# A change to a kernel

A Trainium2 kernel in raw Bass. Each change is traced through the code before it is run; then its result is given, and at the end why.

## The inputs

From the reference program:

~~~python
kernel_name = 'mk_audio_tower_d1_tok_audfeat512_r4_846b75'
~~~

The reference program's inputs, by name, type and shape:

~~~text
x: float32 [64, 125, 32]
L0_tok_W: float32 [128, 512]
L0_tok_b: float32 [128]
L0_attn_Wq: float32 [128, 128]
L0_attn_bq: float32 [128]
L0_attn_Wk: float32 [128, 128]
L0_attn_bk: float32 [128]
L0_attn_Wv: float32 [128, 128]
L0_attn_bv: float32 [128]
L0_attn_Wo: float32 [128, 128]
L0_attn_bo: float32 [128]
L0_attn_gamma: float32 [128]
L0_attn_beta: float32 [128]
L0_ffn_rc_w1: float32 [128, 128, 3]
L0_ffn_rc_b1: float32 [128]
L0_ffn_rc_w2: float32 [10, 128, 3]
L0_ffn_rc_b2: float32 [10]
L0_ffn_sh_w1: float32 [512, 128, 9]
L0_ffn_sh_b1: float32 [512]
L0_ffn_sh_w2: float32 [128, 512, 1]
L0_ffn_sh_b2: float32 [128]
L0_ffn_e_w1: float32 [10, 128, 512]
L0_ffn_e_b1: float32 [10, 512]
L0_ffn_e_w2: float32 [10, 512, 128]
L0_ffn_e_b2: float32 [10, 128]
L0_ffn_ln_g: float32 [128]
L0_ffn_ln_b: float32 [128]
~~~

## The kernel

This version passes the check below.

~~~python
from collections import namedtuple
from contextlib import ExitStack
import numpy as np
import concourse.bass as bass
from concourse import mybir
F32 = mybir.dt.float32
F32R = mybir.dt.float32r
ALU = mybir.AluOpType
ACT = mybir.ActivationFunctionType
AX = mybir.AxisListType
P = 128
B, LX, FEATS = 64, 125, 32
STRIDE, PATCH = 8, 16
T = 1 + (LX - PATCH) // STRIDE
N = B * T
NT = N // P
D = 128
KP = PATCH * FEATS // P
JX = 2 * (T - 1) + KP
H, DH = 8, 16
R = H * T
EPS = 1e-5
NEG = -1e30
E, DHID = 10, 512
HC = DHID // P
KSH, KRC = 9, 3
HALVES = [(0, 512), (512, N)]
X_PARTS = [(0, 2 * 4 + 1), (2 * 4 + 1, JX // 2)]
TILES = [range(0, 4), range(4, NT)]
TILE_RANGE = [slice(0, 4), slice(4, NT)]
G4 = 4
NG = B // G4
C_BQ, C_BK, C_BV, C_RC1 = range(4)
C_SH1 = 4
C_E1 = C_SH1 + HC
C_SH2 = C_E1 + E * HC
C_E2 = C_SH2 + 1
C_N = C_E2 + E
R_TOK, R_BO, R_GAMMA, R_BETA, R_RC2, R_LNG, R_LNB = range(7)
R_N = 7
NC1 = 2
FIRST_HALF = 1
LAST = (FIRST_HALF, 1 - FIRST_HALF)
NSHARED_FIRST = 5
KQ = H + 3 * DH
VCOLS = 32 + DH
Job = namedtuple("Job", "expert half chunk width")
Unit = namedtuple("Unit", "expert half last")
def plan_jobs():
    def chunks(e, hf):
        return [Job(e, hf, c, HALVES[hf][1] - HALVES[hf][0]) for c in range(HC)]
    shared = chunks(None, 0) + chunks(None, 1)
    jobs, rest = shared[:NSHARED_FIRST], shared[NSHARED_FIRST:]
    for e in range(E):
        for hf in (FIRST_HALF, 1 - FIRST_HALF):
            jobs += chunks(e, hf)
            if rest and hf != FIRST_HALF:
                jobs.append(rest.pop(0))
    return jobs
JOBS = plan_jobs()
NJ = len(JOBS)
UNITS = [Unit(j.expert, j.half, n) for n, j in enumerate(JOBS) if j.chunk == HC - 1]
NUP, UP0 = 4, 2
NHID, NTT = 6, 3
NRAW, NWE, NGB = 4, 5, 4
LAG = 4
END_LAG = LAG + 1
LX_JOB, GT_STEP = 1, 2
NET = 4
QKV_BANK = [(4, 5), (6, 7), (0, 1)]
SPLITS = {0: (1,), 1: (2,), 2: (3,), 3: (4,)}
def last_job(e):
    return max(n for n, j in enumerate(JOBS) if j.expert == e)
def last_unit(e):
    return max(n for n, u in enumerate(UNITS) if u.expert == e)
for _e in range(NWE, E):
    SPLITS[last_job(_e - NWE) + LAG + 2] = (_e,)
GATES = {last_job(_e - NGB) + END_LAG + 2: (_e,) for _e in range(NGB, E)}
def dve_low(j):
    return j % 2 == 1
def lows(j, dve):
    return sum(dve_low(n) == dve for n in range(j + 1))
def unit_of(j):
    return next(n for n, u in enumerate(UNITS) if (u.expert, u.half) == (JOBS[j].expert, JOBS[j].half))
def parity(u):
    return sum(x.expert is not None for x in UNITS[:u]) % 2
def before(u):
    same = [n for n in range(u) if UNITS[n].expert is not None]
    return same[-2] if len(same) >= 2 else None
def ending(step):
    return [n for n, u in enumerate(UNITS) if u.last == step - END_LAG]
def conv_pieces(taps, half):
    lo, hi = HALVES[half]
    mid = taps // 2
    out = []
    for tap in [mid] + [k for k in range(taps) if k != mid]:
        d = (tap - mid) * B
        a, b = max(lo, -d), min(hi, N - d)
        if a < b:
            out.append((tap, a, b, a + d))
    return out
def build(nc, xT, wtok, wqkvo, wrc1, wrc2, wsh1, wsh2, we1, we2, cols, rows, qmask, kmask, ident, tri, out):
    with ExitStack() as ctx:
        def sb(name, shape, dt=F32, scope=ctx):
            return scope.enter_context(nc.sbuf_tensor(name, shape, dt))
        sems = {}
        def S(name):
            if name not in sems:
                sems[name] = ctx.enter_context(nc.semaphore(name))
            return sems[name]
        xT_s = sb("xT_s", [P, 2, JX // 2, B])
        wtok_s = sb("wtok_s", [P, KP, D])
        wqkvo_s = sb("wqkvo_s", [P, 4, D])
        wrc2_s = sb("wrc2_s", [P, KRC, E])
        wrc1_s = sb("wrc1_s", [P, KRC, D])
        wrc1_h = sb("wrc1_h", [P, KRC, D], F32R)
        wrc1_l = sb("wrc1_l", [P, KRC, D], F32R)
        raw = sb("raw", [P, KSH * DHID])
        wsh1_h = sb("wsh1_h", [P, KSH, DHID], F32R)
        wsh1_l = sb("wsh1_l", [P, KSH, DHID], F32R)
        wsh2_s = sb("wsh2_s", [P, HC, D])
        wsh2_h = sb("wsh2_h", [P, HC, D], F32R)
        wsh2_l = sb("wsh2_l", [P, HC, D], F32R)
        cols_s = sb("cols_s", [P, C_N])
        hcol = sb("hcol", [P, HC])
        rows_s = sb("rows_s", [P, R_N, D])
        ident_s = sb("ident_s", [P, P])
        tri_s = sb("tri_s", [P, E, E])
        rawr = raw[:].rearrange("p (s n) -> p s n", n=KSH * DHID // NRAW)[:, :, 0:2 * DHID]
        raw9 = raw[:].rearrange("p (k n) -> p k n", k=KSH)
        h = sb("h", [P, NT, D])
        x1 = sb("x1", [P, NT, D])
        x1bo = sb("x1bo", [P, NT, D])
        hbeta = sb("hbeta", [P, NT, D])
        xnT = sb("xnT", [P, N])
        cT = sb("cT", [P, N])
        xh = sb("xh", [P, N], F32R)
        xl = sb("xl", [P, N], F32R)
        o, on, rT, h2 = x1bo, x1, xnT, h
        zT = x1bo[:].rearrange("p i d -> p (i d)")
        yt = [t[:].rearrange("p i d -> p (i d)")[:, 0:512] for t in (x1, hbeta)]
        gatesT = cT[0:E, :]
        spare = xT_s[:].rearrange("p a j b -> p (a j b)")
        x3 = spare[:, 0:NT * D].rearrange("p (i d) -> p i d", d=D)
        z = spare[:, NT * D:2 * NT * D].rearrange("p (i d) -> p i d", d=D)
        stats = sb("stats", [P, 4, NT, 6])
        mv = sb("mv", [P, 4, NT, 2])
        veps = sb("veps", [P, 4, NT])
        rstd = sb("rstd", [P, 4, NT])
        mhalf = sb("mhalf", [P, NT])
        b2c = sb("b2c", [P, E])
        mx = sb("mx", [R, B])
        nmx = sb("nmx", [R, B], F32R)
        ones_f = sb("ones_f", [R, B])
        ones_r = sb("ones_r", [R, B], F32R)
        qm_f = sb("qm_f", [H, R])
        km_f = sb("km_f", [H, R])
        att = ExitStack()
        QR = sb("QR", [KQ + 1, R, B], F32R, att)
        qk = sb("qk", [P, 4, N], F32R, att)
        vT = sb("vT", [P, N], F32, att)
        KR = sb("KR", [KQ + 1, R, B], F32R, att)
        VR = sb("VR", [R, VCOLS, B], F32, att)
        ET = qk[0:R].bitcast(F32).rearrange("p n (j r) -> p n j r", r=R)[:, :, 0:G4]
        rden = sb("rden", [DH, 2, G4 * R], F32, att)
        att.close()
        ctx_rows = ExitStack()
        CR = sb("CR", [DH, R, B], F32, ctx_rows)
        ctx_rows.close()
        WE_h = sb("WE_h", [P, NWE, 2 * DHID], F32R)
        WE_l = sb("WE_l", [P, NWE, 2 * DHID], F32R)
        Gb = sb("Gb", [P, NGB, N])
        rr = sb("rr", [P, 2, 512])
        ex = sb("ex", [P, 2, 512])
        tt = sb("tt", [P, NTT, 512])
        hh = sb("hh", [P, NHID, NC1 + 512], F32R)
        hl = sb("hl", [P, NHID, NC1 + 512], F32R)
        L = sb("L", [P, NT, E])
        m1 = sb("m1", [P, NT])
        Ld = sb("Ld", [P, NT, E])
        Lx = sb("Lx", [P, NT, E])
        gt, eq = (Gb[:, k, 0:NT * E * E].rearrange("p (i e f) -> p i e f", i=NT, e=E) for k in range(2))
        rank = sb("rank", [P, NT, E])
        gates = sb("gates", [P, NT, E])
        den = sb("den", [P, NT])
        v_dram = nc.dram_tensor("v_feat", (D, N), F32, kind="Internal").ap()
        qk_dram = nc.dram_tensor("qk_feat", (4, D, N), F32, kind="Internal").ap()
        g_dram = nc.dram_tensor("gates_feat", (E, N), F32, kind="Internal").ap()
        ps = [ctx.enter_context(nc.psum_tensor(f"bank{i}", [P, 512], F32)) for i in range(8)]
        block = ctx.enter_context(nc.Block())
        def tiles3(ap, n):
            return ap[:, 0:n * D].rearrange("p (i d) -> p i d", d=D)
        @block.sync
        def _(sp):
            for dst, src in ((qm_f, qmask), (km_f, kmask)):
                sp.dma_start(dst[:], src).then_inc(S("ld_mask"), 16)
            for k, (a, b) in enumerate(X_PARTS):
                sp.dma_start(xT_s[:, :, a:b], xT[:, :, a:b]).then_inc(S(f"ld_x{k}"), 16)
                if k == 0:
                    sp.dma_start(wtok_s[:], wtok).then_inc(S("ld_tok"), 16)
            for dst, src in ((rows_s, rows), (ident_s, ident), (cols_s, cols), (tri_s, tri)):
                sp.dma_start(dst[:], src).then_inc(S("ld_cst"), 16)
            sp.dma_start(wqkvo_s[:], wqkvo).then_inc(S("ld_qkvo"), 16)
            for k in range(3):
                sp.dma_start(raw9[:, 3 * k:3 * k + 3, :], wsh1[:, 3 * k:3 * k + 3, :]).then_inc(S("ld_sh1"), 16)
            sp.dma_start(wsh2_s[:], wsh2).then_inc(S("ld_sh2"), 16)
            sp.dma_start(wrc1_s[:], wrc1).then_inc(S("ld_rc"), 16)
            sp.dma_start(wrc2_s[:], wrc2).then_inc(S("ld_rc"), 16)
            for n, made in ((0, "qkh_done"), (2, "qkh_done"), (1, "qkl_done"), (3, "qkl_done")):
                sp.wait_ge(S(made), 2 * (n // 2 + 1))
                sp.dma_start(qk_dram[n], qk[:, n, :].bitcast(F32)).then_inc(S(f"qk_out{n}"), 16)
            for dst, k, n in ((QR, 0, 0), (QR, 1, 0), (KR, 0, 2), (KR, 2, 2), (QR, 2, 1), (KR, 1, 3)):
                sp.wait_ge(S(f"qk_out{n}"), 16)
                a = H + k * DH
                sp.dma_start(dst[a:a + DH].bitcast(F32).rearrange("e (c l) b -> e c (l b)", c=H),
                             qk_dram[n].rearrange("(c e) n -> e c n", e=DH)).then_inc(S("rows_in"), 16)
            sp.wait_ge(S("v_done"), 2)
            sp.dma_start(v_dram, vT[:]).then_inc(S("v_out"), 16)
            sp.wait_ge(S("ones_done"), 1)
            sp.dma_start(KR[KQ:KQ + 1, :, :].bitcast(F32), ones_r[:].bitcast(F32)).then_inc(S("ones_in"), 16)
            sp.wait_ge(S("v_out"), 16)
            for c in range(H):
                sp.dma_start(VR[c * T:(c + 1) * T, 0:DH, :],
                             v_dram[c * DH:(c + 1) * DH, :].rearrange("e (l b) -> l e b", b=B)).then_inc(S("v_in"), 16)
            for k in range(2):
                sp.wait_ge(S("nmx_done"), k + 1)
                bs = slice(k * B // 2, (k + 1) * B // 2)
                sp.dma_start(QR[KQ:KQ + 1, :, bs].bitcast(F32), nmx[:, bs].bitcast(F32)).then_inc(S(f"mrow_in{k}"), 16)
            def load_expert(e):
                if e >= NRAW:
                    sp.wait_ge(S("we_l_done"), e - NRAW + 1)
                    sp.wait_ge(S("we_h_done"), e - NRAW + 1)
                sp.dma_start(rawr[:, e % NRAW, 0:DHID], we1[:, e, :]).then_inc(S(f"ld_e{e % NRAW}"), 16)
                sp.dma_start(rawr[:, e % NRAW, DHID:2 * DHID], we2[:, e].rearrange("p c d -> p (c d)")).then_inc(S(f"ld_e{e % NRAW}"), 16)
            sp.wait_ge(S("sh1_split"), 1)
            for e in range(NRAW):
                load_expert(e)
            sp.wait_ge(S("ctx_done"), NG)
            for c in range(0, H, 2):
                sp.dma_start(cT[c * DH:(c + 1) * DH, :], CR[:, c * T:(c + 1) * T, :].rearrange("e l b -> e (l b)")).then_inc(S("c_in"), 16)
            for e in range(NRAW, E):
                load_expert(e)
            for n, i in enumerate([i for hf in LAST for i in TILES[hf]]):
                sp.wait_ge(S("out_done"), n + 1)
                sp.dma_start(out[:, 2 * i:2 * i + 2, :].rearrange("b t d -> t b d"), z[:, i, :]).then_inc(S("stored"), 16)
            sp.wait_ge(S("stored"), 16 * NT)
        @block.gpsimd
        def _(pool):
            pool.memset(mhalf[:], -0.5).then_inc(S("pool_cst"), 1)
            pool.memset(VR[:, DH:VCOLS, :], 1.0).then_inc(S("pool_cst"), 1)
            pool.memset(ones_f[:], 1.0).then_inc(S("pool_cst"), 1)
            pool.wait_ge(S("pool_cst"), 3)
            def inv_std(n, k=0):
                pool.wait_ge(S("var_done"), n + k + 1)
                sl = TILE_RANGE[LAST[k]] if n == 3 else slice(0, NT)
                pool.tensor_tensor(rstd[:, n, sl], veps[:, n, sl], mhalf[:, sl], ALU.pow).then_inc(S("rstd_done"), 1)
            inv_std(0)
            pool.wait_ge(S("x1_done"), NT)
            pool.wait_ge(S("ld_cst"), 16 * 4)
            pool.tensor_tensor(x1bo[:], x1[:], rows_s[:, R_BO:R_BO + 1, :].broadcast_to([P, NT, D]), ALU.add).then_inc(S("x1bo_done"), 1)
            pool.tensor_tensor(hbeta[:], h[:], rows_s[:, R_BETA:R_BETA + 1, :].broadcast_to([P, NT, D]), ALU.add).then_inc(S("hbeta_done"), 1)
            for k in range(3):
                pool.wait_ge(S("w_h_done"), k + 1)
                ins = pool.tensor_tensor(wsh1_l[:, 3 * k:3 * k + 3, :], raw9[:, 3 * k:3 * k + 3, :], wsh1_h[:, 3 * k:3 * k + 3, :], ALU.subtract)
            ins.then_inc(S("sh1_split"), 1)
            pool.wait_ge(S("w_h_done"), 5)
            pool.tensor_tensor(wsh2_l[:], wsh2_s[:], wsh2_h[:], ALU.subtract).then_inc(S("sh2_split"), 1)
            pool.tensor_tensor(wrc1_l[:], wrc1_s[:], wrc1_h[:], ALU.subtract).then_inc(S("rc_split"), 1)
            for n in (1, 2):
                inv_std(n)
            def low(j):
                pool.wait_ge(S("hh_done"), j + 1)
                w = JOBS[j].width
                pool.tensor_tensor(hl[:, j % NHID, NC1:NC1 + w], tt[:, j % NTT, 0:w], hh[:, j % NHID, NC1:NC1 + w], ALU.subtract)\
                    .then_inc(S("hl_pool"), 1)
            pool.wait_ge(S("z_zero"), 1)
            def accumulate(u):
                lo, hi = HALVES[UNITS[u].half]
                pool.wait_ge(S("yt_done"), u + 1)
                if u:
                    pool.wait_ge(S("z_add"), u)
                pool.tensor_tensor(zT[:, lo:hi], zT[:, lo:hi], yt[u % 2][:, 0:hi - lo], ALU.add).then_inc(S("z_add"), 1)
            for step in range(NJ + END_LAG):
                if step < NJ and not dve_low(step):
                    low(step)
                for u in ending(step):
                    accumulate(u)
            for k in range(2):
                inv_std(3, k)
        @block.tensor
        def _(pe):
            mm = nc.tensor.matmul
            pe.wait_ge(S("ld_tok"), 16)
            for hf in range(2):
                pe.wait_ge(S(f"ld_x{hf}"), 16)
                for i in TILES[hf]:
                    col = (i - TILES[hf][0]) * D
                    for k in range(KP):
                        a = 2 * i + k // 2
                        ins = mm(ps[hf][:, col:col + D], xT_s[:, k % 2, a:a + 2, :], wtok_s[:, k, :],
                                 start=(k == 0), stop=(k == KP - 1))
                ins.then_inc(S("tok_mm"), 1)
            def transposes(src, done, banks, tag):
                for hf in range(2):
                    pe.wait_ge(S(done), TILES[hf][-1] + 1)
                    for i in TILES[hf]:
                        col = (i - TILES[hf][0]) * P
                        ins = nc.tensor.transpose(ps[banks[hf]][:, col:col + P], src[:, i, :], ident_s[:])
                    ins.then_inc(S(tag), 1)
            pe.wait_ge(S("ld_cst"), 16 * 4)
            transposes(x1, "x1_done", (2, 3), "x1T_mm")
            pe.wait_ge(S("ld_qkvo"), 16)
            for n in range(3):
                for hf, (lo, hi) in enumerate(HALVES):
                    pe.wait_ge(S("x1T_done"), hf + 1)
                    mm(ps[QKV_BANK[n][hf]][:, 0:hi - lo], wqkvo_s[:, n, :], xnT[:, lo:hi], start=True, stop=True).then_inc(S("qkv_mm"), 1)
            def group(bank, st, sm, g):
                for j in range(G4):
                    b = g * G4 + j
                    q_ap, k_ap = QR[0:KQ + sm, :, b], KR[0:KQ + sm, :, b]
                    ins = mm(ps[bank][0:R, j * R:(j + 1) * R], k_ap if sm else q_ap, q_ap if sm else k_ap,
                             start=True, stop=True)
                ins.then_inc(S(st), 1)
            pe.wait_ge(S("rows_in"), 16 * 6)
            pe.wait_ge(S("mask_done"), 2)
            pe.wait_ge(S("v_done"), 2)
            for g in range(NG):
                if g >= 4:
                    pe.wait_ge(S("mx_done"), g - 3)
                group(g % 4, "s_mm", False, g)
            def context(g):
                pe.wait_ge(S("exp_done"), g + 1)
                if g >= 4:
                    pe.wait_ge(S("ctx_done"), g - 3)
                for j in range(G4):
                    ins = mm(ps[4 + g % 4][0:VCOLS, j * R:(j + 1) * R], VR[:, :, g * G4 + j], ET[:, g % NET, j, :],
                             start=True, stop=True)
                ins.then_inc(S("ctx_mm"), 1)
            pe.wait_ge(S("v_in"), 16 * H)
            pe.wait_ge(S("ones_in"), 16)
            pe.wait_ge(S("mx_done"), NG)
            for g in range(NG):
                pe.wait_ge(S(f"mrow_in{g * 2 // NG}"), 16)
                if g >= 4:
                    pe.wait_ge(S("exp_done"), g - 3)
                group(g % 4, "st_mm", True, g)
                if g:
                    context(g - 1)
            context(NG - 1)
            pe.wait_ge(S("c_in"), 16 * H)
            for hf in range(2):
                for i in TILES[hf]:
                    col = (i - TILES[hf][0]) * D
                    ins = mm(ps[hf][:, col:col + D], cT[:, i * P:(i + 1) * P], wqkvo_s[:, 3, :], start=True, stop=True)
                ins.then_inc(S("o_mm"), 1)
            transposes(x3, "x3_done", (2, 3), "x3T_mm")
            def three(o_ap, w_h, w_l, x_h, x_l, first, last):
                mm(o_ap, w_h, x_h, start=first, stop=False)
                mm(o_ap, w_h, x_l, start=False, stop=False)
                return mm(o_ap, w_l, x_h, start=False, stop=last)
            def conv(bank, hf, w_h, w_l, taps):
                lo, _ = HALVES[hf]
                pieces = conv_pieces(taps, hf)
                for n, (tap, a, b, src) in enumerate(pieces):
                    ins = three(ps[bank][:, a - lo:b - lo], w_h(tap), w_l(tap), xh[:, src:src + b - a], xl[:, src:src + b - a],
                                n == 0, n == len(pieces) - 1)
                return ins
            def up(j):
                job = JOBS[j]
                lo, hi = HALVES[job.half]
                if j >= NUP:
                    pe.wait_ge(S("a2_done"), j - NUP + 1)
                bank = UP0 + j % NUP
                c = job.chunk
                if job.expert is None:
                    ins = conv(bank, job.half, lambda k: wsh1_h[:, k, c * P:(c + 1) * P],
                               lambda k: wsh1_l[:, k, c * P:(c + 1) * P], KSH)
                else:
                    e = job.expert
                    pe.wait_ge(S("we_l_done"), e + 1)
                    ins = three(ps[bank][:, 0:hi - lo], WE_h[:, e % NWE, c * P:(c + 1) * P], WE_l[:, e % NWE, c * P:(c + 1) * P],
                                xh[:, lo:hi], xl[:, lo:hi], True, True)
                ins.then_inc(S("up_mm"), 1)
            def down(j):
                job = JOBS[j]
                w = job.width
                c = job.chunk
                if dve_low(j):
                    pe.wait_ge(S("hl_dve"), lows(j, True))
                else:
                    pe.wait_ge(S("hl_pool"), lows(j, False))
                if job.expert is None:
                    bank, (w_h, w_l) = job.half, (wsh2_h[:, c, :], wsh2_l[:, c, :])
                else:
                    u = unit_of(j)
                    bank = 6 + parity(u)
                    if c == 0:
                        prev = before(u)
                        if prev is not None:
                            pe.wait_ge(S("yt_done"), prev + 1)
                        else:
                            pe.wait_ge(S("gT_done"), 2)
                    sl = slice(DHID + c * P, DHID + (c + 1) * P)
                    w_h, w_l = WE_h[:, job.expert % NWE, sl], WE_l[:, job.expert % NWE, sl]
                a = 0 if job.expert is not None and NC1 + w <= 512 else NC1
                three(ps[bank][:, 0:NC1 + w - a], w_h, w_l, hh[:, j % NHID, a:NC1 + w], hl[:, j % NHID, a:NC1 + w],
                      c == 0, c == HC - 1).then_inc(S("down_mm"), 1)
            pe.wait_ge(S("ld_rc"), 32)
            pe.wait_ge(S("rc_split"), 1)
            for hf in range(2):
                if hf == 0:
                    pe.wait_ge(S("xl_done"), 2)
                conv(6 + hf, hf, lambda k: wrc1_h[:, k, :], lambda k: wrc1_l[:, k, :], KRC).then_inc(S("rc1_mm"), 1)
            pe.wait_ge(S("sh1_split"), 1)
            pe.wait_ge(S("sh2_split"), 1)
            pe.wait_ge(S("z_zero"), 3)
            for step in range(NJ + LAG):
                if step < NJ:
                    up(step)
                if step == 0:
                    pe.wait_ge(S("gelu_done"), 2)
                    for i in range(NT):
                        o_ap = ps[7][:, i * E:(i + 1) * E]
                        a = i * P
                        mm(o_ap, rT[:, a:a + P], wrc2_s[:, 1, :], start=(i == 0), stop=False)
                        for tap, d in ((2, B), (0, -B)):
                            whole = 0 <= a + d and a + d + P <= N
                            if whole:
                                ins = mm(o_ap, rT[:, a + d:a + d + P], wrc2_s[:, tap, :], start=False, stop=(i == NT - 1))
                            elif d < 0:
                                ins = mm(ps[7][B:P, i * E:(i + 1) * E], rT[:, 0:B], wrc2_s[:, tap, :], start=False, stop=False)
                            else:
                                ins = mm(ps[7][0:B, i * E:(i + 1) * E], rT[:, N - B:N], wrc2_s[:, tap, :], start=False, stop=False)
                    ins.then_inc(S("L_mm"), 1)
                if step == GT_STEP:
                    pe.wait_ge(S("gates_done"), 1)
                    for hf in range(2):
                        for i in TILES[hf]:
                            col = (i - TILES[hf][0]) * P
                            ins = nc.tensor.transpose(ps[6 + hf][0:E, col:col + P], gates[:, i, :], ident_s[:])
                        ins.then_inc(S("gT_mm"), 1)
                if step >= LAG:
                    down(step - LAG)
            for n, hf in enumerate(LAST):
                pe.wait_ge(S("z_add"), len(UNITS) - 1 + n)
                lo, _ = HALVES[hf]
                for i in TILES[hf]:
                    j = i - TILES[hf][0]
                    ins = nc.tensor.transpose(ps[2 + hf][:, j * P:(j + 1) * P], zT[:, lo + j * P:lo + (j + 1) * P], ident_s[:])
                ins.then_inc(S("z_mm"), 1)
        @block.scalar
        def _(act):
            A = nc.scalar.activation
            act.wait_ge(S("ld_mask"), 32)
            A(KR[0:H], km_f[:].rearrange("h (r o) -> h r o", o=1).broadcast_to([H, R, B]), ACT.Copy).then_inc(S("mask_done"), 1)
            act.wait_ge(S("pool_cst"), 3)
            A(ones_r[:], ones_f[:], ACT.Copy).then_inc(S("ones_done"), 1)
            act.wait_ge(S("ld_cst"), 16 * 4)
            A(hcol[:], cols_s[:, C_SH1:C_SH1 + HC], ACT.Copy, scale=0.5).then_inc(S("hcol_done"), 1)
            for hf, (lo, hi) in enumerate(HALVES):
                act.wait_ge(S("x1T_mm"), hf + 1)
                A(xnT[:, lo:hi], ps[2 + hf][:, 0:hi - lo], ACT.Copy).then_inc(S("x1T_done"), 1)
            for n in range(2):
                for hf, (lo, hi) in enumerate(HALVES):
                    act.wait_ge(S("qkv_mm"), 2 * n + hf + 1)
                    A(qk[:, 2 * n, lo:hi], ps[QKV_BANK[n][hf]][:, 0:hi - lo], ACT.Identity,
                      bias=cols_s[:, C_BQ + n:C_BQ + n + 1]).then_inc(S("qkh_done"), 1)
            for hf, (lo, hi) in enumerate(HALVES):
                act.wait_ge(S("qkv_mm"), 4 + hf + 1)
                A(vT[:, lo:hi], ps[QKV_BANK[2][hf]][:, 0:hi - lo], ACT.Identity,
                  bias=cols_s[:, C_BV:C_BV + 1]).then_inc(S("v_done"), 1)
            for k in range(3):
                act.wait_ge(S("ld_sh1"), 16 * 3)
                A(wsh1_h[:, 3 * k:3 * k + 3, :], raw9[:, 3 * k:3 * k + 3, :], ACT.Copy).then_inc(S("w_h_done"), 1)
            act.wait_ge(S("ld_sh2"), 16)
            A(wsh2_h[:], wsh2_s[:], ACT.Copy).then_inc(S("w_h_done"), 1)
            act.wait_ge(S("ld_rc"), 32)
            A(wrc1_h[:], wrc1_s[:], ACT.Copy).then_inc(S("w_h_done"), 1)
            for g in range(NG):
                act.wait_ge(S("st_mm"), g + 1)
                if g >= NET:
                    act.wait_ge(S("ctx_mm"), g - NET + 1)
                A(ET[:, g % NET], ps[g % 4][0:R, 0:G4 * R].rearrange("p (j r) -> p j r", j=G4), ACT.Exp,
                  scale=float(DH) ** -0.5).then_inc(S("exp_done"), 1)
            def split_high(e):
                act.wait_ge(S(f"ld_e{e % NRAW}"), 32 * (e // NRAW + 1))
                if e >= NWE:
                    act.wait_ge(S("down_mm"), last_job(e - NWE) + 1)
                A(WE_h[:, e % NWE, :], rawr[:, e % NRAW, :], ACT.Copy).then_inc(S("we_h_done"), 1)
            act.wait_ge(S("ctx_done"), NG)
            for c in range(1, H, 2):
                act.dma_start(cT[c * DH:(c + 1) * DH, :], CR[:, c * T:(c + 1) * T, :].rearrange("e l b -> e (l b)")).then_inc(S("c_in"), 16)
            act.wait_ge(S("c_in"), 16 * H)
            for hf, (lo, hi) in enumerate(HALVES):
                if hf == 0:
                    split_high(0)
                act.wait_ge(S("x3T_mm"), hf + 1)
                A(xh[:, lo:hi], ps[2 + hf][:, 0:hi - lo], ACT.Copy).then_inc(S("xh_done"), 1)
            for hf, (lo, hi) in enumerate(HALVES):
                act.wait_ge(S("rc1_mm"), hf + 1)
                A(rT[:, lo:hi], ps[6 + hf][:, 0:hi - lo], ACT.Gelu, bias=cols_s[:, C_RC1:C_RC1 + 1]).then_inc(S("gelu_done"), 1)
            for j, job in enumerate(JOBS):
                w = job.width
                shared = job.expert is None
                bias = hcol[:, job.chunk:job.chunk + 1] if shared else \
                    cols_s[:, C_E1 + job.expert * HC + job.chunk:C_E1 + job.expert * HC + job.chunk + 1]
                act.wait_ge(S("up_mm"), j + 1)
                if j >= 2:
                    act.wait_ge(S("tt_done"), j - 1)
                A(rr[:, j % 2, 0:w], ps[UP0 + j % NUP][:, 0:w], ACT.Identity if shared else ACT.Relu, bias=bias,
                  scale=0.5 if shared else 1.0).then_inc(S("a1_done"), 1)
                A(ex[:, j % 2, 0:w], ps[UP0 + j % NUP][:, 0:w], ACT.Tanh if shared else ACT.Exp, bias=bias,
                  scale=0.5 if shared else 1.0).then_inc(S("a2_done"), 1)
                if j == LX_JOB:
                    act.wait_ge(S("Ld_done"), 1)
                    A(Lx[:], Ld[:], ACT.Exp).then_inc(S("Lx_done"), 1)
                if j == GT_STEP + 1:
                    act.wait_ge(S("gT_done"), 2)
                    act.dma_start(g_dram, gatesT).then_inc(S("g_out"), 16)
                if j == GT_STEP + 2:
                    act.wait_ge(S("g_out"), 16)
                    for e in range(NGB):
                        act.dma_start(Gb[:, e, :], g_dram[e:e + 1, :].broadcast_to([P, N])).then_inc(S(f"Gb_in{e}"), 16)
                for e in SPLITS.get(j, ()):
                    split_high(e)
                for e in GATES.get(j, ()):
                    act.wait_ge(S("yt_done"), last_unit(e - NGB) + 1)
                    act.dma_start(Gb[:, e % NGB, :], g_dram[e:e + 1, :].broadcast_to([P, N])).then_inc(S(f"Gb_in{e % NGB}"), 16)
        @block.vector
        def _(dve):
            V = nc.vector
            chain = [0]
            def link(ins):
                chain[0] += 1
                ins.then_inc(S("dve_chain"), 1)
                dve.wait_ge(S("dve_chain"), chain[0])
            def bc(row):
                return rows_s[:, row:row + 1, :]
            def layernorm_stats(n, src, tiles=range(NT), k=0):
                for i in tiles:
                    ins = V.bn_stats(stats[:, n, i, :], src[:, i, :])
                link(ins)
                for i in tiles:
                    ins = V.bn_aggr(mv[:, n, i, :], stats[:, n, i, :])
                link(ins)
                sl = slice(tiles[0], tiles[-1] + 1)
                V.tensor_scalar(veps[:, n, sl], mv[:, n, sl, 1], EPS, None, ALU.add).then_inc(S("var_done"), 1)
                dve.wait_ge(S("rstd_done"), n + k + 1)
            def normalise(n, dst, src, tag, tiles=range(NT)):
                for i in tiles:
                    V.tensor_scalar(dst[:, i, :], src[:, i, :], mv[:, n, i, 0:1], rstd[:, n, i:i + 1],
                                    ALU.subtract, ALU.mult).then_inc(S(tag), 1)
            dve.wait_ge(S("ld_mask"), 32)
            V.tensor_copy(QR[0:H], qm_f[:].rearrange("h (r o) -> h r o", o=1).broadcast_to([H, R, B])).then_inc(S("mask_done"), 1)
            dve.wait_ge(S("ld_cst"), 16 * 4)
            for hf in range(2):
                dve.wait_ge(S("tok_mm"), hf + 1)
                n = len(TILES[hf])
                i0 = TILES[hf][0]
                link(V.tensor_tensor(h[:, i0:i0 + n, :], tiles3(ps[hf], n), bc(R_TOK).broadcast_to([P, n, D]), ALU.add))
            layernorm_stats(0, h)
            normalise(0, x1, h, "x1_done")
            for n in range(2):
                for hf, (lo, hi) in enumerate(HALVES):
                    dve.wait_ge(S("qkh_done"), 2 * n + hf + 1)
                    V.scalar_tensor_tensor(qk[:, 2 * n + 1, lo:hi], ps[QKV_BANK[n][hf]][:, 0:hi - lo],
                                           cols_s[:, C_BQ + n:C_BQ + n + 1], qk[:, 2 * n, lo:hi], ALU.add, ALU.subtract)\
                        .then_inc(S("qkl_done"), 1)
            for g in range(NG):
                dve.wait_ge(S("s_mm"), g + 1)
                V.tensor_reduce(mx[:, g * G4:(g + 1) * G4], ps[g % 4][0:R, 0:G4 * R].rearrange("p (j s) -> p j s", j=G4),
                                AX.X, ALU.max).then_inc(S("mx_done"), 1)
                if (g + 1) % (NG // 2) == 0:
                    k = g // (NG // 2)
                    bs = slice(k * B // 2, (k + 1) * B // 2)
                    dve.wait_ge(S("mx_done"), g + 1)
                    V.tensor_scalar(nmx[:, bs], mx[:, bs], -1.0, None, ALU.mult).then_inc(S("nmx_done"), 1)
            for g in range(NG):
                dve.wait_ge(S("ctx_mm"), g + 1)
                bank, rd = ps[4 + g % 4], rden[:, g % 2, :]
                link(V.reciprocal(rd, bank[32:VCOLS, 0:G4 * R]))
                V.tensor_tensor(CR[:, :, g * G4:(g + 1) * G4].rearrange("e r b -> e b r"),
                                bank[0:DH, 0:G4 * R].rearrange("e (b r) -> e b r", b=G4),
                                rd.rearrange("e (b r) -> e b r", b=G4), ALU.mult).then_inc(S("ctx_done"), 1)
            for hf in range(2):
                dve.wait_ge(S("o_mm"), hf + 1)
                dve.wait_ge(S("x1bo_done"), 1)
                n = len(TILES[hf])
                i0 = TILES[hf][0]
                link(V.tensor_tensor(o[:, i0:i0 + n, :], tiles3(ps[hf], n), x1bo[:, i0:i0 + n, :], ALU.add))
            layernorm_stats(1, o)
            normalise(1, on, o, "on_done")
            dve.wait_ge(S("on_done"), NT)
            dve.wait_ge(S("hbeta_done"), 1)
            link(V.tensor_tensor(on[:], on[:], bc(R_GAMMA).broadcast_to([P, NT, D]), ALU.mult))
            link(V.tensor_tensor(h2[:], on[:], hbeta[:], ALU.add))
            layernorm_stats(2, h2)
            normalise(2, x3, h2, "x3_done")
            for hf, (lo, hi) in enumerate(HALVES):
                dve.wait_ge(S("xh_done"), hf + 1)
                V.tensor_tensor(xl[:, lo:hi], ps[2 + hf][:, 0:hi - lo], xh[:, lo:hi], ALU.subtract).then_inc(S("xl_done"), 1)
            def split_low(e):
                dve.wait_ge(S("we_h_done"), e + 1)
                V.tensor_tensor(WE_l[:, e % NWE, :], rawr[:, e % NRAW, :], WE_h[:, e % NWE, :], ALU.subtract)\
                    .then_inc(S("we_l_done"), 1)
            def router_a():
                dve.wait_ge(S("L_mm"), 1)
                link(V.tensor_tensor(L[:], ps[7][:, 0:NT * E].rearrange("p (i e) -> p i e", e=E),
                                     rows_s[:, R_RC2:R_RC2 + 1, 0:E].broadcast_to([P, NT, E]), ALU.add))
                link(V.tensor_reduce(m1[:], L[:], AX.X, ALU.max))
                V.tensor_tensor(Ld[:], L[:], m1[:].rearrange("p (i o) -> p i o", o=1).broadcast_to([P, NT, E]),
                                ALU.subtract).then_inc(S("Ld_done"), 1)
            def router_b():
                other = L[:].rearrange("p i (o f) -> p i o f", o=1).broadcast_to([P, NT, E, E])
                mine = L[:].rearrange("p i (e o) -> p i e o", o=1).broadcast_to([P, NT, E, E])
                V.tensor_tensor(gt, other, mine, ALU.is_gt)
                link(V.tensor_tensor(eq, other, mine, ALU.is_equal))
                link(V.tensor_tensor(eq, eq, tri_s[:].rearrange("p (o e) f -> p o e f", o=1).broadcast_to([P, NT, E, E]),
                                     ALU.mult))
                link(V.tensor_tensor(gt, gt, eq, ALU.add))
                link(V.tensor_reduce(rank[:], gt, AX.X, ALU.add))
                dve.wait_ge(S("Lx_done"), 1)
                link(V.scalar_tensor_tensor(gates[:], rank[:], 1.5, Lx[:], ALU.is_lt, ALU.mult))
                link(V.tensor_reduce(den[:], gates[:], AX.X, ALU.add))
                link(V.reciprocal(den[:], den[:]))
                V.tensor_tensor(gates[:], gates[:], den[:].rearrange("p (i o) -> p i o", o=1).broadcast_to([P, NT, E]),
                                ALU.mult).then_inc(S("gates_done"), 1)
            def job_body(j):
                job = JOBS[j]
                w = job.width
                dve.wait_ge(S("a2_done"), j + 1)
                if j >= NTT:
                    dve.wait_ge(S("hl_pool"), lows(j - NTT, False))
                    dve.wait_ge(S("hl_dve"), lows(j - NTT, True)) if lows(j - NTT, True) else None
                shared = job.expert is None
                V.scalar_tensor_tensor(tt[:, j % NTT, 0:w], ex[:, j % 2, 0:w], 1.0, rr[:, j % 2, 0:w],
                                       ALU.add if shared else ALU.min, ALU.mult if shared else ALU.add)\
                    .then_inc(S("tt_done"), 1)
                dve.wait_ge(S("tt_done"), j + 1)
                if j >= NHID:
                    dve.wait_ge(S("down_mm"), j - NHID + 1)
                V.tensor_copy(hh[:, j % NHID, NC1:NC1 + w], tt[:, j % NTT, 0:w]).then_inc(S("hh_done"), 1)
                if dve_low(j):
                    dve.wait_ge(S("hh_done"), j + 1)
                    V.tensor_tensor(hl[:, j % NHID, NC1:NC1 + w], tt[:, j % NTT, 0:w], hh[:, j % NHID, NC1:NC1 + w], ALU.subtract)\
                        .then_inc(S("hl_dve"), 1)
            def unit_end(u):
                unit = UNITS[u]
                lo, hi = HALVES[unit.half]
                dve.wait_ge(S("down_mm"), unit.last + 1)
                if u >= 2:
                    dve.wait_ge(S("z_add"), u - 1)
                if unit.expert is None:
                    V.tensor_scalar(yt[u % 2][:, 0:hi - lo], ps[unit.half][:, 0:hi - lo], cols_s[:, C_SH2:C_SH2 + 1],
                                    None, ALU.add).then_inc(S("yt_done"), 1)
                else:
                    dve.wait_ge(S(f"Gb_in{unit.expert % NGB}"), 16 * (unit.expert // NGB + 1))
                    bank, e = ps[6 + parity(u)], unit.expert
                    a = NC1 if unit.half == FIRST_HALF else 0
                    if a:
                        link(V.tensor_tensor(b2c[:, e:e + 1], bank[:, 0:1], cols_s[:, C_E2 + e:C_E2 + e + 1], ALU.add))
                    V.scalar_tensor_tensor(yt[u % 2][:, 0:hi - lo], bank[:, a:a + hi - lo], b2c[:, e:e + 1],
                                           Gb[:, e % NGB, lo:hi], ALU.add, ALU.mult).then_inc(S("yt_done"), 1)
            split_low(0)
            V.memset(zT, 0.0).then_inc(S("z_zero"), 1)
            V.memset(hh[:, :, 0:NC1].bitcast(F32), -1.0).then_inc(S("z_zero"), 1)
            V.memset(hl[:, :, 0:NC1].bitcast(F32), 0.0).then_inc(S("z_zero"), 1)
            for step in range(NJ + END_LAG):
                if step < NJ:
                    job_body(step)
                if step == LX_JOB - 1:
                    router_a()
                if step == LX_JOB:
                    router_b()
                if step == LX_JOB:
                    pass
                if step == GT_STEP:
                    for hf, (lo, hi) in enumerate(HALVES):
                        dve.wait_ge(S("gT_mm"), hf + 1)
                        V.tensor_copy(gatesT[:, lo:hi], ps[6 + hf][0:E, 0:hi - lo]).then_inc(S("gT_done"), 1)
                for e in SPLITS.get(step, ()):
                    split_low(e)
                for u in ending(step):
                    unit_end(u)
            link(V.tensor_tensor(h2[:], h2[:], bc(R_LNB).broadcast_to([P, NT, D]), ALU.add))
            for k, hf in enumerate(LAST):
                dve.wait_ge(S("z_mm"), k + 1)
                n = len(TILES[hf])
                i0 = TILES[hf][0]
                link(V.tensor_tensor(z[:, i0:i0 + n, :], tiles3(ps[2 + hf], n), x3[:, i0:i0 + n, :], ALU.add))
                layernorm_stats(3, z, TILES[hf], k)
                normalise(3, z, z, "zn_done", TILES[hf])
                dve.wait_ge(S("zn_done"), n if k == 0 else NT)
                link(V.tensor_tensor(z[:, i0:i0 + n, :], z[:, i0:i0 + n, :], bc(R_LNG).broadcast_to([P, n, D]), ALU.mult))
                for i in TILES[hf]:
                    V.tensor_tensor(z[:, i, :], z[:, i, :], h2[:, i, :], ALU.add).then_inc(S("out_done"), 1)
def shape_constants():
    c, l = np.divmod(np.arange(R), T)
    head = (l * H + c) // T
    same = (np.arange(H)[:, None] == head[None, :]).astype(np.float32)
    q, k = same, np.where(same > 0, 0.0, NEG).astype(np.float32)
    tri = np.ascontiguousarray(np.broadcast_to(np.tril(np.ones((E, E), np.float32), -1), (P, E, E)))
    return q, k, np.eye(P, dtype=np.float32), tri
def kernel(**inputs):
    import numpy as _np
    import concourse.bacc as _bacc
    from concourse import mybir as _mybir
    from concourse.bass_utils import run_bass_kernel_spmd as _run
    a = {k: _np.asarray(v) for k, v in inputs.items()}
    f = lambda n: a["L0_ffn_" + n]
    at = lambda n: a["L0_attn_" + n]
    colv = _np.zeros((P, C_N), _np.float32)
    for n, name in ((C_BQ, "bq"), (C_BK, "bk"), (C_BV, "bv")):
        colv[:, n] = at(name)
    colv[:, C_RC1] = f("rc_b1")
    colv[:, C_SH2] = f("sh_b2")
    colv[:, C_E2:] = f("e_b2").T
    colv[:, C_SH1:C_E1] = f("sh_b1").reshape(HC, P).T
    colv[:, C_E1:C_SH2] = f("e_b1").reshape(E * HC, P).T
    rc2 = _np.zeros(D, _np.float32)
    rc2[:E] = f("rc_b2")
    rowv = _np.stack([a["L0_tok_b"], at("bo"), at("gamma"), at("beta"), rc2, f("ln_g"), f("ln_b")])
    qmask, kmask, ident, tri = shape_constants()
    laid = {
        "xT": a["x"].reshape(B, LX * FEATS)[:, :JX * P].reshape(B, JX // 2, 2, P).transpose(3, 2, 1, 0),
        "wtok": a["L0_tok_W"].T.reshape(KP, P, D).transpose(1, 0, 2),
        "wqkvo": _np.stack([at("Wq").T, at("Wk").T, at("Wv").T, at("Wo").T], axis=1),
        "wrc1": f("rc_w1").transpose(1, 2, 0),
        "wrc2": f("rc_w2").transpose(1, 2, 0),
        "wsh1": f("sh_w1").transpose(1, 2, 0),
        "wsh2": f("sh_w2")[:, :, 0].T.reshape(HC, P, D).transpose(1, 0, 2),
        "we1": f("e_w1").transpose(1, 0, 2),
        "we2": f("e_w2").reshape(E, HC, P, D).transpose(2, 0, 1, 3),
        "cols": colv,
        "rows": _np.broadcast_to(rowv[None], (P, R_N, D)),
        "qmask": qmask, "kmask": kmask, "ident": ident, "tri": tri,
    }
    nc = _bacc.Bacc("TRN2", target_bir_lowering=False, num_devices=1)
    arrays, args = {}, []
    for name, v in laid.items():
        v = _np.ascontiguousarray(v)
        arrays[name] = v
        args.append(nc.dram_tensor(name, v.shape, _mybir.dt.from_np(v.dtype), kind="ExternalInput").ap())
    args.append(nc.dram_tensor("out", (B, T, D), F32, kind="ExternalOutput").ap())
    build(nc, *args)
    r = _run(nc, [arrays], core_ids=[0])
    return r.results[0]["out"]
~~~

## The check

Each version is built for the chip and then run in the instruction-level simulator with its race detector on. The run must end, and the outputs must be finite and agree with the reference within bounds. A version can fail by a data race, a semaphore race, a deadlock, NaN or inf, wrong values, a read of memory that it has not written, or a refusal by the build. The simulator fills memory that was never written with NaN and refuses most reads of bytes that still belong to an earlier tile.

## Change 1, to the kernel above

~~~diff
--- before.py
+++ after.py
@@ -133,14 +133,15 @@
         x1bo = sb("x1bo", [P, NT, D])
         hbeta = sb("hbeta", [P, NT, D])
         xnT = sb("xnT", [P, N])
-        cT = sb("cT", [P, N])
+        cT = sb("cT", [P, T, B])
         xh = sb("xh", [P, N], F32R)
         xl = sb("xl", [P, N], F32R)
+        gatesT = cT[0:E].rearrange("e l b -> e (l b)")
         o, on, rT, h2 = x1bo, x1, xnT, h
         zT = x1bo[:].rearrange("p i d -> p (i d)")
         yt = [t[:].rearrange("p i d -> p (i d)")[:, 0:512] for t in (x1, hbeta)]
-        gatesT = cT[0:E, :]
         spare = xT_s[:].rearrange("p a j b -> p (a j b)")
+        cx = spare[:, 0:2 * N].rearrange("p (l k b) -> p l k b", k=2, b=B)
         x3 = spare[:, 0:NT * D].rearrange("p (i d) -> p i d", d=D)
         z = spare[:, NT * D:2 * NT * D].rearrange("p (i d) -> p i d", d=D)
         stats = sb("stats", [P, 4, NT, 6])
@@ -157,16 +158,16 @@
         km_f = sb("km_f", [H, R])
         att = ExitStack()
         QR = sb("QR", [KQ + 1, R, B], F32R, att)
+        KR = sb("KR", [KQ + 1, R, B], F32R, att)
         qk = sb("qk", [P, 4, N], F32R, att)
         vT = sb("vT", [P, N], F32, att)
-        KR = sb("KR", [KQ + 1, R, B], F32R, att)
         VR = sb("VR", [R, VCOLS, B], F32, att)
         ET = qk[0:R].bitcast(F32).rearrange("p n (j r) -> p n j r", r=R)[:, :, 0:G4]
-        rden = sb("rden", [DH, 2, G4 * R], F32, att)
         att.close()
         ctx_rows = ExitStack()
-        CR = sb("CR", [DH, R, B], F32, ctx_rows)
+        CR = sb("CR", [DH, R * 2, B], F32, ctx_rows)
         ctx_rows.close()
+        CR4 = CR[:].rearrange("e (r k) b -> e r k b", k=2)
         WE_h = sb("WE_h", [P, NWE, 2 * DHID], F32R)
         WE_l = sb("WE_l", [P, NWE, 2 * DHID], F32R)
         Gb = sb("Gb", [P, NGB, N])
@@ -190,6 +191,10 @@
         block = ctx.enter_context(nc.Block())
         def tiles3(ap, n):
             return ap[:, 0:n * D].rearrange("p (i d) -> p i d", d=D)
+        def gather_chunk(queue, k, c):
+            bs = slice(k * B // 2, (k + 1) * B // 2)
+            queue.dma_start(spare[c * DH:(c + 1) * DH, 0:2 * N].rearrange("p (n b) -> p n b", b=B)[:, :, bs],
+                            CR[:, 2 * c * T:2 * (c + 1) * T, bs]).then_inc(S(f"c_in{k}"), 16)
         @block.sync
         def _(sp):
             for dst, src in ((qm_f, qmask), (km_f, kmask)):
@@ -235,9 +240,11 @@
             sp.wait_ge(S("sh1_split"), 1)
             for e in range(NRAW):
                 load_expert(e)
-            sp.wait_ge(S("ctx_done"), NG)
-            for c in range(0, H, 2):
-                sp.dma_start(cT[c * DH:(c + 1) * DH, :], CR[:, c * T:(c + 1) * T, :].rearrange("e l b -> e (l b)")).then_inc(S("c_in"), 16)
+            for k in range(2):
+                sp.wait_ge(S("num_done"), (k + 1) * NG // 2)
+                sp.wait_ge(S("den_done"), (k + 1) * NG // 2)
+                for c in range(0, H, k + 1):
+                    gather_chunk(sp, k, c)
             for e in range(NRAW, E):
                 load_expert(e)
             for n, i in enumerate([i for hf in LAST for i in TILES[hf]]):
@@ -331,7 +338,8 @@
             def context(g):
                 pe.wait_ge(S("exp_done"), g + 1)
                 if g >= 4:
-                    pe.wait_ge(S("ctx_done"), g - 3)
+                    pe.wait_ge(S("num_done"), g - 3)
+                    pe.wait_ge(S("den_done"), g - 3)
                 for j in range(G4):
                     ins = mm(ps[4 + g % 4][0:VCOLS, j * R:(j + 1) * R], VR[:, :, g * G4 + j], ET[:, g % NET, j, :],
                              start=True, stop=True)
@@ -347,11 +355,11 @@
                 if g:
                     context(g - 1)
             context(NG - 1)
-            pe.wait_ge(S("c_in"), 16 * H)
+            pe.wait_ge(S("c_done"), 2)
             for hf in range(2):
                 for i in TILES[hf]:
                     col = (i - TILES[hf][0]) * D
-                    ins = mm(ps[hf][:, col:col + D], cT[:, i * P:(i + 1) * P], wqkvo_s[:, 3, :], start=True, stop=True)
+                    ins = mm(ps[hf][:, col:col + D], cT[:, 2 * i:2 * i + 2, :].rearrange("p l b -> p (l b)"), wqkvo_s[:, 3, :], start=True, stop=True)
                 ins.then_inc(S("o_mm"), 1)
             transposes(x3, "x3_done", (2, 3), "x3T_mm")
             def three(o_ap, w_h, w_l, x_h, x_l, first, last):
@@ -476,23 +484,31 @@
             A(wsh2_h[:], wsh2_s[:], ACT.Copy).then_inc(S("w_h_done"), 1)
             act.wait_ge(S("ld_rc"), 32)
             A(wrc1_h[:], wrc1_s[:], ACT.Copy).then_inc(S("w_h_done"), 1)
+            def denominators(g):
+                act.wait_ge(S("ctx_mm"), g + 1)
+                A(CR4[:, :, 1, g * G4:(g + 1) * G4].rearrange("e r b -> e b r"),
+                  ps[4 + g % 4][32:VCOLS, 0:G4 * R].rearrange("e (b r) -> e b r", b=G4), ACT.Copy).then_inc(S("den_done"), 1)
             for g in range(NG):
                 act.wait_ge(S("st_mm"), g + 1)
                 if g >= NET:
                     act.wait_ge(S("ctx_mm"), g - NET + 1)
                 A(ET[:, g % NET], ps[g % 4][0:R, 0:G4 * R].rearrange("p (j r) -> p j r", j=G4), ACT.Exp,
                   scale=float(DH) ** -0.5).then_inc(S("exp_done"), 1)
+                if g:
+                    denominators(g - 1)
+            denominators(NG - 1)
             def split_high(e):
                 act.wait_ge(S(f"ld_e{e % NRAW}"), 32 * (e // NRAW + 1))
                 if e >= NWE:
                     act.wait_ge(S("down_mm"), last_job(e - NWE) + 1)
                 A(WE_h[:, e % NWE, :], rawr[:, e % NRAW, :], ACT.Copy).then_inc(S("we_h_done"), 1)
-            act.wait_ge(S("ctx_done"), NG)
+            act.wait_ge(S("num_done"), NG)
+            act.wait_ge(S("den_done"), NG)
             for c in range(1, H, 2):
-                act.dma_start(cT[c * DH:(c + 1) * DH, :], CR[:, c * T:(c + 1) * T, :].rearrange("e l b -> e (l b)")).then_inc(S("c_in"), 16)
-            act.wait_ge(S("c_in"), 16 * H)
+                gather_chunk(act, 1, c)
             for hf, (lo, hi) in enumerate(HALVES):
                 if hf == 0:
+                    act.wait_ge(S("c_done"), 2)
                     split_high(0)
                 act.wait_ge(S("x3T_mm"), hf + 1)
                 A(xh[:, lo:hi], ps[2 + hf][:, 0:hi - lo], ACT.Copy).then_inc(S("xh_done"), 1)
@@ -575,13 +591,27 @@
                     bs = slice(k * B // 2, (k + 1) * B // 2)
                     dve.wait_ge(S("mx_done"), g + 1)
                     V.tensor_scalar(nmx[:, bs], mx[:, bs], -1.0, None, ALU.mult).then_inc(S("nmx_done"), 1)
+            def invert(k, l0, l1):
+                den = cx[:, l0:l1, 1, k * B // 2:(k + 1) * B // 2]
+                V.reciprocal(den, den).then_inc(S("inv_done"), 1)
+            def divide(k):
+                dve.wait_ge(S("inv_done"), 2 * (k + 1))
+                bs = slice(k * B // 2, (k + 1) * B // 2)
+                V.tensor_tensor(cT[:, :, bs], cx[:, :, 0, bs], cx[:, :, 1, bs], ALU.mult).then_inc(S("c_done"), 1)
             for g in range(NG):
                 dve.wait_ge(S("ctx_mm"), g + 1)
-                bank, rd = ps[4 + g % 4], rden[:, g % 2, :]
-                link(V.reciprocal(rd, bank[32:VCOLS, 0:G4 * R]))
-                V.tensor_tensor(CR[:, :, g * G4:(g + 1) * G4].rearrange("e r b -> e b r"),
-                                bank[0:DH, 0:G4 * R].rearrange("e (b r) -> e b r", b=G4),
-                                rd.rearrange("e (b r) -> e b r", b=G4), ALU.mult).then_inc(S("ctx_done"), 1)
+                V.tensor_copy(CR4[:, :, 0, g * G4:(g + 1) * G4].rearrange("e r b -> e b r"),
+                              ps[4 + g % 4][0:DH, 0:G4 * R].rearrange("e (b r) -> e b r", b=G4)).then_inc(S("num_done"), 1)
+                if g == NG - 4:
+                    dve.wait_ge(S("c_in0"), 16 * H)
+                    invert(0, 0, T // 2)
+                if g == NG - 2:
+                    invert(0, T // 2, T)
+            divide(0)
+            dve.wait_ge(S("c_in1"), 16 * H)
+            invert(1, 0, T // 2)
+            invert(1, T // 2, T)
+            divide(1)
             for hf in range(2):
                 dve.wait_ge(S("o_mm"), hf + 1)
                 dve.wait_ge(S("x1bo_done"), 1)
~~~

### Trace

1. Hunks in order.
 - `cT` becomes `[P, T, B]`, and `gatesT` becomes a flattened view of it. `cx` is a new view of `spare`.
 - `KR` moves next to `QR`, `rden` goes, and `CR` doubles to `[DH, 2R, B]` with the view `CR4`.
 - `gather_chunk` is new, with semaphores `c_in0` and `c_in1`.
 - SP gathers in two halves after `num_done` and `den_done`.
 - PE: `context` waits on both new counts; the output projection waits `c_done` and reads `cT` in 3-D.
 - ACT: `denominators(g)` copies PSUM partitions 32:48. ACT gathers odd chunks of half 1 and waits `c_done` before `split_high(0)`.
 - DVE: numerator copies, `invert`, `divide`; the `ctx_done` work goes.

2. Constants: T=14, R=112, B=64, N=896, NT=7, NG=16, JX=30, VCOLS=48. `xT_s` has 2·15·64=1920 floats per partition, and `cx` needs 2·896=1792, so it fits. `cT` remains 3584 bytes.

3. Overlay layout. `QR` and `KR` are 112·64·4=28672 bytes each, so together 57344; `CR` is 224·64·4=57344. `CR` therefore covers exactly `QR` and `KR`, on partitions 0:16. Does a `CR` write hit an operand that PE still needs? `CR4[r,k,b]` sits at row 2r+k, column b, and a row of 64 has the same column alignment in `QR` and `KR`. Group g writes only columns 4g to 4g+3 in all 224 rows. PE reads columns 4g to 4g+3 of `QR`/`KR` in `group(g%4, "st_mm", True, g)`, issued before `context(g)`; the Trainium skill's TensorE page states that matmuls start and complete in program order. Both writers wait `ctx_mm >= g+1`. At g=0, PE runs group 0, group 1, context 0, while the writes touch columns 0..3 and later groups read 4 and up. Disjoint, so the enlarged overlay holds. Placing `KR` second is what makes that true.

4. Earlier writers of those bytes: the masks, six `rows_in` loads, the ones row and the m rows. PE waits `mask_done` 2, `rows_in` 96, `ones_in` and `mrow_in` before its reads, so `ctx_mm` carries them. The DMA rows at partition 56 are outside partitions 0:16 anyway.

5. Later occupants. `WE_h` (20480) and `WE_l` start at the same base; `Gb` ends at 55296, and `rr`, `ex`, `tt`, `hh`, `hl` cover `qk`, `vT` and `VR`. The first writer is ACT's `split_high(0)`, now behind `act.wait_ge(S("c_done"), 2)`. `c_done` reaches 2 after `divide(1)`, which follows `dve.wait_ge(S("c_in1"), 16 * H)`; half 0 was awaited at g=12. So all gathers out of `CR` have landed. The DVE memsets of `hh` and `hl` come later on DVE, after `ctx_mm` 16, which covers `VR` and `ET` reads; `vT`'s store is ordered through `v_out`, `v_in` and PE. Every new neighbour is covered.

6. Gather shapes. Destination: 16 partitions, 1792/64=28 rows, 32 columns. Source: `CR[:, 28c:28(c+1), bs]`, also [16, 28, 32]. Row 2l+k of chunk c matches `cx`'s `(l k b)`. Counts: half 0, SP issues c=0..7, giving 128. Half 1, SP issues 0,2,4,6 and ACT 1,3,5,7, giving 128. Both waits ask for 16·8=128, the total, so no partial count can satisfy them. SP waits 8, then 16, on `num_done` and `den_done`; groups 0..7 fill columns 0..31, so half 0 is complete.

7. Could `spare` still be in use? `xT_s` was last read by the token matmuls, which precede `ctx_mm` on PE. `x3` and `z` are written after `o_mm`, which follows `c_done` 2. All 128 partitions of `cx` come from 8·16 gathered rows, so nothing unwritten is read.

8. DVE order. `invert(0,0,7)` follows `c_in0`; `invert(0,7,14)` runs at g=14. `divide(0)` waits `inv_done` 2. Then two more inversions and a wait for 4. Each increment and wait on `inv_done` is DVE's own, with the counts equal to the increments issued so far. The VectorE page warns that its DRAIN does not make same-engine reads after writes safe; these waits supply the order. Inversion of half 0 and the half-1 gathers touch different columns.

9. Deadlock? In ACT's trip g, `denominators(g-1)` needs `ctx_mm` g, meaning `context(g-1)`, which needs `exp_done` g (already issued) and, from index 4, `num_done` and `den_done` g-4. Trip 8: `context(7)` needs both counts at 4, and ACT has already finished seven denominators. Trip 15 needs 11, with 14 done. DVE at g=12 blocks on `c_in0`, which needs `num_done` 8 and `den_done` 8, both reached without trip 13. SP's preceding waits, `sh1_split` and `nmx_done`, come from earlier work. PE's `context(15)` needs counts of 12, and DVE has issued 13 by its pause. The waits drain.

10. PSUM. Bank 4+g%4 is now read by DVE on partitions 0:16 and by ACT on 32:48, with nothing between the two. Is that a conflict? The PSUM page says different quadrants of one bank may be accessed together, and reports such pairs clean; quadrant 0 and quadrant 1 differ. PE's rewrite waits for both readers, `num_done` and `den_done` at g-3. The later PE use of banks 4..7 follows `c_done`, hence all sixteen of each.

11. Values. Partitions 32:48 hold exponent sums through the ones columns of `VR` (16..47). `den` is inverted in place and multiplied with the numerator: the same formula. `cT[:, 2i:2i+2, :]` flattens to tokens 128i to 128i+127, as before. `gatesT` is rewritten on DVE long after `o_mm`. ScalarE and VectorE both may read PSUM and write fp32 to SBUF.

12. Leftover names: the printed `ctx_done`, `c_in` and `rden` uses are all replaced. Space shrinks in the `att` stack.

13. Weighing: no fault survives. The riskiest access is the concurrent DVE and ACT read of one bank, closed by the quadrant split `[0:DH]` against `[32:VCOLS]`; the doubled `CR` is closed by the `ctx_mm` waits and its column alignment. The forecast is a pass, the small doubt being how strictly the detector treats that bank.

Verdict before the run: it passes the check (chance of passing: 85 in 100).

### Result

The version passed the check.

## Why change 1 passed

A near version failed with a data race:

~~~text
RaceCondition: Single-core race (core 0)
WRITE(WE_h) without proper synchronization with prior op READ(CR) that updates c_in1 to 16, but this WRITE only waited on c_in1 >= 0. The prior op is SDMA packets on HWDGE queue of SP (qSPDynamicHW) engines 0,1,2,3,4,5,6,7,8,9,10,11,12,13,14,15 (#54 on engine 0).
Prior Instruction I-126 :  SP DMACopy wait:S[den_done]>=16 out=[dt.float32@xT_s_set+32:[[1920, 16], [64, 28], [1, 32]]] in=[dt.float32@CR_set+32:[[14336, 16], [64, 28], [1, 32]]] queue=qSPDynamicHW mode=Copy oob_is_err=True cce_op=AluOpType.bypass single_packet=False ant_dge_precooked=False  update:S[c_in1]+=16
[cut]
~~~

From that version to this one:

~~~diff
--- before.py
+++ after.py
@@ -509,4 +509,5 @@
             for hf, (lo, hi) in enumerate(HALVES):
                 if hf == 0:
+                    act.wait_ge(S("c_done"), 2)
                     split_high(0)
                 act.wait_ge(S("x3T_mm"), hf + 1)
~~~

The place that could most easily have broken is the overlay. `CR` and `WE_h` share bytes (`ctx_rows.close()` precedes `WE_h`). Without a wait between them, `split_high(0)` would overwrite `WE_h` while gather DMAs may still read `CR`.

The change removes `act.wait_ge(S("c_in"), 16 * H)`, which protected this in the earlier kernel. Its replacement is `act.wait_ge(S("c_done"), 2)`. `c_done` reaches 2 only after `divide(1)`. DVE gets there past `dve.wait_ge(S("c_in0"), 16 * H)` and `dve.wait_ge(S("c_in1"), 16 * H)`, each asking for the full 128. So every read of `CR` has finished.

The near version differs only in lacking that line. Its message names `WRITE(WE_h)` against `READ(CR)`, the SP gather I-126. Its offset 32 and partition 0 make it chunk 0 of half 1, and the write waited only on `c_in1 >= 0`. What ACT still waited for, `num_done`, `den_done` and `ld_e0`, says that the rows are made and the weights are in, but not that the half-1 gathers have read.

The rule comes from the message and the code; the DMA page of the Trainium skill agrees that only the full semaphore increment shows a DMA has finished.

The trace in hindsight. The forecast was right, and step 5 decided it: it finds `split_high(0)` as the first writer over `CR` and follows `c_done` back to both `c_in` waits.

One statement there is incomplete: "`rr`, `ex`, `tt`, `hh`, `hl` cover `qk`, `vT` and `VR`". By the declared sizes `rr` starts at 55296 and `CR` ends at 57344, so the first 2048 bytes of `rr` lie on `CR`. The same wait covers them, since ACT writes `rr` later.

The remaining counts hold when recomputed. Step 13 ranks the shared PSUM bank as riskiest, whereas the near run shows the overlay wait. The pass settles the detector's view of that bank in the simulator; the chip was not run.

To carry over. When a change replaces a wait for DMA completion with later counts, check that the first write over the DMA's source bytes, under any overlaid name, still follows the full completion count, directly or through another engine.
